# Four stacked attention layers with a feed-forward block over four sequences

A Trainium2 kernel in Tile, and a series of changes to it. Each change is traced through the code, then its result is given.

The kernel keeps four sequences of 1024 rows by 256 features in SBUF and updates them in place through four layers, the first two in units of four heads. In one `step`, TensorE computes the maxima scores of one unit (`Max0`, `Max1`) and the weight scores of the unit before it (`Sum0`, `Lin1`, `Win1`). The negated maxima are transposed and added into spare rows of `qT`, so that the score matmuls subtract them, and `settle` divides the weighted sums by the sum held in column `DH`. Normalising, projecting, the feed-forward block and the output projection run as generators, which `Job` paces by shares of a step. Tile orders the engines by the traced accesses; the three `qks` buffers and the slots of each tag bound how much can be live at once.

## The inputs

The reference program's inputs, by name, type and shape:

~~~text
x: float32 [4, 1024, 256]
ctx_1024: float32 [4, 77, 256]
fside_Bx16xSxS2_0: float32 [4, 16, 1024, 77]
mask_Bx16xSxS2_bk0: bool [4, 16, 1024, 77]
L0_xattn_w_qkv: float32 [256, 768]
L0_xattn_b_qkv: float32 [768]
L0_xattn_w_ckv: float32 [256, 512]
L0_xattn_b_ckv: float32 [512]
L0_xattn_g1: float32 [256]
L0_xattn_be1: float32 [256]
L0_xattn_g2: float32 [256]
L0_xattn_be2: float32 [256]
L0_xattn_gf: float32 [256]
L0_xattn_bf: float32 [256]
L0_xattn_w1: float32 [256, 1024]
L0_xattn_b1: float32 [1024]
L0_xattn_w2: float32 [1024, 256]
L0_xattn_b2: float32 [256]
L1_xattn_norm_w: float32 [256]
L1_xattn_Wq: float32 [256, 256]
L1_xattn_Wkv: float32 [256, 512]
L1_xattn_Wqf: float32 [16, 16]
L1_xattn_Wkf: float32 [16, 16]
L1_xattn_Wwin: float32 [256, 512]
L1_xattn_Wout: float32 [512, 256]
L2_xattn_Wq: float32 [256, 256]
L2_xattn_bq: float32 [256]
L2_xattn_Wk: float32 [256, 256]
L2_xattn_bk: float32 [256]
L2_xattn_Wv: float32 [256, 256]
L2_xattn_bv: float32 [256]
L2_xattn_Wo: float32 [256, 256]
L2_xattn_bo: float32 [256]
L2_xattn_gamma: float32 [256]
L2_xattn_beta: float32 [256]
L3_xattn_wq: float32 [256, 1024]
L3_xattn_wk: float32 [256, 1024]
L3_xattn_wv: float32 [256, 1024]
L3_xattn_wo: float32 [1024, 256]
L3_xattn_norm_w: float32 [256]
~~~

## The kernel

This version passes the check below. Parts that the changes do not touch are left out, as marked.

~~~python
from contextlib import ExitStack
import numpy as np
import concourse.bass as bass
import concourse.tile as tile
from concourse import mybir
from concourse.masks import make_identity
from concourse._compat import with_exitstack
F32 = mybir.dt.float32
U8 = mybir.dt.uint8
BF16 = mybir.dt.bfloat16
AF = mybir.ActivationFunctionType
ALU = mybir.AluOpType
AX = mybir.AxisListType
P = 128
NB, T, D, S = 4, 1024, 256, 77
H, DH, FF = 16, 16, 1024
NT = T // P
HP = 32
HH = H // 2
WIN = 64
HK = H * S
VW, VX = DH + 1, HP - DH - 1
NEG = -1.0e30
SC = 0.25
@with_exitstack
def tile_xattn_seq(ctx: ExitStack, tc: tile.TileContext, d: dict, out: bass.AP):
    nc = tc.nc
    cpool = ctx.enter_context(tc.tile_pool(name="const", bufs=1))
    wpool = ctx.enter_context(tc.tile_pool(name="weights", bufs=1))
    small = ctx.enter_context(tc.tile_pool(name="small", bufs=2))
    first = ExitStack()
    work = first.enter_context(tc.tile_pool(name="work", bufs=2))
    big = ctx.enter_context(tc.tile_pool(name="big", bufs=2, space=bass.MemoryType.PSUM))
    sm = ctx.enter_context(tc.tile_pool(name="sm", bufs=3, space=bass.MemoryType.PSUM))
    pvp = ctx.enter_context(tc.tile_pool(name="pv", bufs=1, space=bass.MemoryType.PSUM))
    put = [0.0]
    def mm(o, lhsT, rhs, start=True, stop=True, **kw):
        n = 1
        for k in rhs.shape[1:]:
# ... lines 40 to 42 left out
    ident = cpool.tile([P, P], F32, name="ident")
    make_identity(nc, ident)
    xs = []
    ctxT = cpool.tile([P, NB, 2, S], F32, name="ctxT")
    def load_x(b):
        xb = cpool.tile([P, NT, D], F32, name=f"x{b}")
# ... lines 49 to 54 left out
    def load_ctx(b):
        ct = small.tile([S, D], F32, name="ct", tag="sT")
        nc.sync.dma_start(out=ct, in_=d["ctx_1024"][b])
        pt = sm.tile([P, 2, S], F32, name="pt", tag="sm")
# ... lines 59 to 61 left out
    def load_plain(w_sb, w_dram):
        nc.sync.dma_start(out=w_sb, in_=w_dram.rearrange("(c p) n -> p c n", p=P))
    def load_padded(w_sb, w_dram):
        st = small.tile([P, 2, D], F32, name="st", tag="sT")
# ... lines 66 to 71 left out
    def load_cols(col, v_dram):
        nc.sync.dma_start(out=col, in_=v_dram.rearrange("(c p) -> p c", p=P))
    def load_row(t_sb, v_dram):
        nc.sync.dma_start(out=t_sb, in_=v_dram.partition_broadcast(t_sb.shape[0]))
# ... lines 76 to 78 left out
    def load_cols_of(*keys):
        for key, n in keys:
            cols[key] = cpool.tile([P, n], F32, name="c_" + key)
            load_cols(cols[key], d[key])
    load_cols_of(("L0_xattn_g1", 2), ("L0_xattn_be1", 2))
    low = cpool.tile([P, 1], F32, name="low")
    nc.gpsimd.memset(low, NEG)
    nhalf = cpool.tile([P, NT], F32, name="nhalf")
    nc.gpsimd.memset(nhalf, -0.5)
    onecol = cpool.tile([P, 1], F32, name="onecol")
# ... lines 89 to 92 left out
    def plain_pair(name):
        w = wpool.tile([P, 2048], F32, name=name, tag="s1")
        return w[:, 0:1024].rearrange("p (k c n) -> p k c n", k=2, c=2)
    wqk0 = plain_pair("wqk0")
    load_plain(wqk0[:, 0], d["L0_xattn_w_qkv"][:, 0:256])
    bqk0 = cpool.tile([P, 4], F32, name="bqk0")
    load_cols(bqk0, d["L0_xattn_b_qkv"][0:512])
    load_plain(wqk0[:, 1], d["L0_xattn_w_qkv"][:, 256:512])
    s2 = wpool.tile([P, 2048], F32, name="s2", tag="s2")
# ... lines 102 to 107 left out
    bck0 = cpool.tile([P, 2], F32, name="bck0")
    load_cols(bck0, d["L0_xattn_b_ckv"][0:256])
    qks = [work.tile([P, 2, T + S], F32, name=f"qk{i}", tag=f"qk{i}", bufs=1) for i in range(3)]
    def clear(qk):
        nc.gpsimd.memset(qk, 0.0)
        nc.scalar.activation(qk[:, 1, :], qk[:, 1, :], AF.Identity, bias=onecol, scale=1.0)
    zrow = cpool.tile([4, P], F32, name="zrow")
    nc.gpsimd.memset(zrow, 0.0)
    rows = {}
    def row_tile(key, tag, v_dram, n=P):
        rows[key] = wpool.tile([P, D], F32, name="r_" + key, tag=tag)
        load_row(rows[key][:n], v_dram)
# ... lines 120 to 124 left out
    ctn = work.tile([S, NB - 1, D], F32, name="ctn", tag="hT", bufs=3)
# ... lines 126 to 128 left out
    w2s = wpool.tile([P, 2, 2, D], F32, name="w2s", tag="s3")
# ... lines 130 to 134 left out
    def load3(key, pool, tag, **kw):
        l3[key] = pool.tile([P, 2 if key in ("wk", "wv") else 8, 1024 if key in ("wk", "wv") else D],
                            F32, name="l3" + key, tag=tag, **kw)
        load_plain(l3[key], d["L3_" + key])
    load3("wk", wpool, "s4")
    for b in range(2, NB):
        load_x(b)
    load3("wq", work, "y", bufs=1)
    def other_contexts():
        for b in range(1, NB):
            pt = sm.tile([P, 2, S], F32, name="pt", tag="sm")
            for c in range(2):
                nc.tensor.transpose(pt[:, c, :], ctn[:, b - 1, c * P : c * P + P], ident[:S, :S])
            nc.vector.tensor_copy(ctxT[:, b], pt)
            yield
    ffw = {}
    whole = []
    def load_w1():
        ffw[1] = wpool.tile([P, 2, FF], F32, name="w1", tag="s3")
        load_plain(ffw[1], d["L0_xattn_w1"])
    def load_w2():
        row_tile("b2", "r5", d["L0_xattn_b2"])
        ffw[2] = wpool.tile([P, 8, D], F32, name="w2", tag="s4")
        load_plain(ffw[2], d["L0_xattn_w2"])
# ... lines 159 to 162 left out
    identb = cpool.tile([P, P], BF16, name="identb")
    maskd = work.tile([P, 4, P], BF16, name="maskd", tag="maskd", bufs=1)
    maskw = work.tile([P, 2, P + WIN], BF16, name="maskw", tag="maskw", bufs=1)
    hsel = work.tile([P, HH], F32, name="hsel", tag="hsel", bufs=1)
    hsel4 = work.tile([P, 4], F32, name="hsel4", tag="hsel4", bufs=1)
    mrow = [work.tile([P, 4, P], F32, name=f"mrow{i}", tag=f"mrow{i}", bufs=1) for i in range(2)]
    mpart = [work.tile([P, 4, 4, 3], F32, name=f"mpart{i}", tag=f"mpart{i}", bufs=1) for i in range(2)]
    vas = [work.tile([P, NT, HH * VW + VX], F32, name=f"va{i}", tag=f"va{i}", bufs=1) for i in range(2)]
    vcs = [work.tile([S, H * VW + VX], F32, name=f"vc{i}", tag=f"vc{i}", bufs=1) for i in range(2)]
    def first_constants():
        clear(qks[0])
        for m in mpart:
            nc.gpsimd.memset(m, NEG)
        nc.gpsimd.tensor_copy(identb, ident)
        nc.gpsimd.memset(maskd, 0.0)
        nc.gpsimd.affine_select(
            out=maskd, in_=maskd, compare_op=ALU.is_ge, fill=NEG, base=0,
            pattern=[[0, 4], [-1, P]], channel_multiplier=1,
        )
# ... lines 182 to 185 left out
    def head_masks():
# ... lines 187 to 195 left out
        nc.vector.tensor_reduce(
            hsel4, hsel.rearrange("p (g e) -> p e g", e=4), axis=AX.X, op=ALU.add
        )
    def later_constants():
# ... lines 200 to 202 left out
        yield
        nc.gpsimd.memset(maskw, 0.0)
        nc.gpsimd.affine_select(
            out=maskw, in_=maskw, compare_op=ALU.is_ge, fill=NEG, base=WIN,
            pattern=[[0, 2], [-1, P + WIN]], channel_multiplier=1,
        )
        nc.gpsimd.affine_select(
            out=maskw, in_=maskw, compare_op=ALU.is_ge, fill=NEG, base=0,
            pattern=[[0, 2], [1, P + WIN]], channel_multiplier=-1,
        )
        nc.gpsimd.memset(maskw[:, 0, 0:WIN], NEG)
        yield
    def heads_of(v):
        n = v.shape[-1] // VW * VW
        v = v[..., 0:n]
        names = "p t (h r) -> p t h r" if len(v.shape) == 3 else "p (h r) -> p h r"
        return v.rearrange(names, r=VW)[..., 0:DH]
    def inv_std(rs, mv, eps, rms):
        if rms:
            nc.gpsimd.tensor_tensor(rs, mv[:, :, 0], mv[:, :, 0], ALU.mult)
            nc.gpsimd.tensor_tensor(rs, rs, mv[:, :, 1], ALU.add)
            nc.gpsimd.tensor_scalar_add(rs, rs, eps)
        else:
            nc.gpsimd.tensor_scalar_add(rs, mv[:, :, 1], eps)
        nc.gpsimd.tensor_tensor(rs, rs, nhalf, ALU.pow)
    def stats_job(res, src_of, eps, rms):
        st = small.tile([P, NT, 6], F32, name="st6", tag="st6")
        mv = small.tile([P, NT, 2], F32, name="mv", tag="mv", bufs=3)
        rs = small.tile([P, NT], F32, name="rs", tag="rs", bufs=3)
# ... lines 232 to 250 left out
    def to_features(xT, src_of, mv, rs, g, be):
        for q in range(2):
            xn = []
            for t in range(4 * q, 4 * q + 4):
# ... lines 255 to 257 left out
                xt = small.tile([P, D], F32, name="xn", tag="xn", bufs=4)
# ... lines 259 to 262 left out
            for c in range(2):
                pt = sm.tile([P, 4, P], F32, name="ptx", tag="sm")
# ... lines 265 to 277 left out
    def project_eight(st, w, half, xT, bias, n):
        for q in range(T // n):
            pp = sm.tile([P, n], F32, name="pp", tag="sm")
            for c in range(2):
                mm(
                    pp, w[:, c, P * half : P * half + P], xT[:, c, n * q : n * q + n],
                    start=(c == 0), stop=(c == 1),
                )
            o = st[:, n * q : n * q + n]
            if bias is None:
                nc.scalar.copy(o, pp)
            else:
                nc.scalar.activation(o, pp, AF.Identity, bias=bias, scale=1.0)
            yield
    def spread(dst, st, g):
        for j in range(4):
            r = slice(64 * g + DH * j, 64 * g + DH * j + DH)
            nc.sync.dma_start(out=dst[HP * j : HP * j + DH], in_=st[r, :])
    def stage():
        return [
            work.tile([P, NT, P], F32, name="st8", tag="lw", bufs=4).rearrange("p t n -> p (t n)")
            for _ in range(2)
        ]
    def project_values(dst, xT, w, col0, brow):
        for q in range(4):
            pv = sm.tile([P, 2, P], F32, name="ppv", tag="sm")
# ... lines 304 to 320 left out
    def context_values(b, w, brow):
        v = vcs[b % 2]
        pv = sm.tile([S, D], F32, name="pvc", tag="sm")
# ... lines 324 to 333 left out
    def normalise(pv, dst_of, eps):
        n = pv.shape[1]
        rec = small.tile([P, n], F32, name="rec", tag="rec", bufs=4)
# ... lines 337 to 342 left out
    def defer(gaps, fn):
        later.append([gaps, fn])
    class Job:
        def __init__(self, gen, n, a=0.0, b=1.0, rest=False, us=0.0):
            self.gen, self.n, self.a, self.b, self.did, self.rest = gen, n, a, b, 0, rest
            self.us = us
        def late(self, share):
            want = self.n * min(1.0, max(0.0, (share - self.a) / (self.b - self.a)))
            return want - self.did
        def piece(self):
            self.did += 1
            return next(self.gen, StopIteration) is not StopIteration
# ... lines 355 to 384 left out
    def flush():
        while pending:
            pending.pop(0)()
        while later:
            gap(0.0, ())
# ... lines 390 to 398 left out
    def pair_tile():
        return big.tile([P, 2, 512], F32, name="ps", tag="big")
    def step(items, jobs):
        bursts = []
        behind = 0
        for m, t in items:
            cols = max(i.cols for i in (m, t) if i)
            if m and t:
                for p in range(2):
                    bursts.append(((m, p), (t, 1 - p), p and t, 1, cols, p * behind))
            else:
                one = m or t
                bursts.append(((one, 0), (one, 1), t, 2, cols, behind if t else 0))
            if t:
                behind = t.cols
        work = sum(j.n * j.us for j in jobs)
        if work:
            reads = [0.3 + n * (0.1 + c / 455.0) - f / 600.0 for *_, n, c, f in bursts]
            lo, hi = -3.0, 30.0
            for _ in range(40):
                more = (lo + hi) / 2
                if sum(max(0.0, r + more) for r in reads) > work:
                    hi = more
                else:
                    lo = more
            needs = [max(0.0, r + lo) for r in reads]
        else:
            needs = [max(160.0, 140 + n * c - 0.8 * f) for *_, n, c, f in bursts]
        total, at, left = sum(needs), 0.0, 0.0
        for (*parts, t, _, _, _), need in zip(bursts, needs):
            burst([(i, p, pair_tile()) for i, p in parts])
            if t and pending:
                pending.pop(0)()
            at += need
            left += need
            was = put[0]
            gap(at / total, jobs)
            fill(at / total, jobs, was + left)
            left -= put[0] - was
            if t:
                pending.append(t.sums)
        for j in jobs:
            j.end()
    def rows_of(j):
        return slice(HP * j, HP * j + HP)
    def maxima_into(qT, q0, m):
        pm = sm.tile([P, 4, P], F32, name="pm", tag="sm")
        for i in range(4):
            nc.tensor.transpose(pm[:, i, :], m[:, i, :], ident)
        qs = qT[:, q0 : q0 + 512]
        nc.vector.tensor_tensor(qs, pm.rearrange("p i n -> p (i n)"), qs, ALU.add)
    def extra_of(m):
        return m.rearrange("p i (j r) -> p i j r", r=HP)[:, :, :, DH]
    def settle(pv, dst_of, eps, then=None):
        sT = small.tile([P, 512], F32, name="sT", tag="sT")
        nc.scalar.copy(sT, pv)
        def rest():
            pt = sm.tile([P, 4, 4, HP], F32, name="pt4", tag="sm")
            for i in range(4):
                nc.tensor.transpose(
                    pt[:, i].rearrange("p j r -> p (j r)"), sT[:, P * i : P * i + P], ident
                )
            rec = small.tile([P, 4, 4], F32, name="rec4", tag="rec4")
            if eps is None:
                nc.vector.reciprocal(rec, pt[:, :, :, DH])
            else:
                nc.vector.tensor_scalar(rec, pt[:, :, :, DH], eps, None, ALU.add)
                nc.vector.reciprocal(rec, rec)
            nc.vector.tensor_tensor(
                dst_of() if callable(dst_of) else dst_of, pt[:, :, :, 0:DH], rec.unsqueeze(3).to_broadcast([P, 4, 4, DH]), ALU.mult
            )
            if then:
                then()
        defer(1, rest)
    sums_in = {}
    class Max0:
        def __init__(self, u, segs, last):
            self.u, self.segs, self.last, self.own = u, segs, last, None
            if isinstance(segs, int):
                self.own = segs
# ... lines 479 to 482 left out
        def matmuls(self, p, ps):
            u = self.u
            heads = tuple(enumerate((2 * p, 2 * p + 1)))
            rounds, o = [], 0
            for t, _, k0, k1 in self.segs:
                qs = slice(P * t, P * t + P)
                rounds.append([
                    ((ps[:, i, o : o + k1 - k0], u["qT"][rows_of(j), qs],
                      u["kT"][rows_of(j), k0:k1]), dict(start=(o == 0), stop=True))
                    for i, j in heads
                ])
                o += k1 - k0
            if self.own is not None:
                rounds.append([
                    ((ps[:, i], identb, maskd.rearrange("p k n -> p (k n)")),
                     dict(start=False, stop=True))
                    for i in range(2)
                ])
# ... lines 501 to 522 left out
                def into():
                    maxima_into(u["qT"], 512 * bl, m)
                    u["maxed"].add(bl)
# ... lines 526 to 531 left out
    def maxima0(u):
        return [Max0(u, segs, {4: 0, 10: 1}.get(i)) for i, segs in enumerate(MAX0)]
    class Sum0:
        def __init__(self, u, bl, kts, last):
            self.u, self.bl, self.kts, self.last = u, bl, kts, last
            self.n = S if kts[0] < 0 else P
# ... lines 538 to 557 left out
        def take(self, p, ps):
            if self.pe is None:
                self.pe = work.tile([P, 4, 512], F32, name="pe", tag="pe")
# ... lines 561 to 569 left out
        def sums(self):
            u, bl, n = self.u, self.bl, self.n
            quad = u["quad"]
            if self.kts[0] < 0:
                sums_in[0] = pvp.tile([P, 512], F32, name="pv0", tag="pv")
            pv = sums_in[0]
            for kt, a, q, w in self.places():
                for j in range(4):
# ... lines 578 to 581 left out
                    mm(
                        pv[rows_of(j), q : q + w], lv[:, 0:HP], self.pe[:n, j, a : a + w],
                        start=(kt < 0), stop=self.last, skip_group_check=True,
                    )
            if self.last:
                got = []
                def ao():
                    t = small.tile([P, 768], F32, name="ao", tag="ao", bufs=1)
                    got.append(t[:, 0 : 16 * DH])
                    return got[0].rearrange("p (t j r) -> p t j r", t=4, r=DH)
                x = xs[u["b"]]
                xh = x[:, 4 * bl : 4 * bl + 4, 64 * quad : 64 * quad + 64]
                def add():
                    nc.gpsimd.tensor_tensor(xh, xh, got[0].rearrange("p (t n) -> p t n", t=4), ALU.add)
                settle(pv, ao, None, add)
    def weights0(u):
        return [
            Sum0(u, bl, kts, kts == (4 * bl + 2,)) for bl in range(2)
            for kts in ((-1,), *((kt,) for kt in range(4 * bl + 1)), (4 * bl + 1, 4 * bl + 3), (4 * bl + 2,))
        ]
    shared = {}
    made = []
    def new_unit(b, quad):
        qk = qks[len(made) % 3]
        made.append(quad)
        nc.sync.dma_start(
            out=qk[DH::HP, 0, 0:T].rearrange("p (i n) -> p i n", n=P),
            in_=zrow.unsqueeze(1).to_broadcast([4, NT, P]),
        )
        return dict(b=b, quad=quad, qT=qk[:, 0, :], kT=qk[:, 1, :], maxed=set())
    def heads0(b, half, dst):
        def begin(quad):
            u = dst[0, b, quad] = new_unit(b, quad)
            u["va"], u["vc"] = vas[half], vcs[b % 2]
            spread(u["kT"][:, 0:S], shared["kc", b][:, half, :], quad % 2)
            return u["qT"], u["kT"][:, S:]
        sts = stage()
        to = begin(2 * half)
        xT = shared["xT0", b]
        for k in range(2):
            yield from project_eight(
                sts[k], wqk0[:, k], half, xT, bqk0[:, 2 * k + half : 2 * k + half + 1], D
            )
            spread(to[k][:, 0:T], sts[k], 0)
        to = begin(2 * half + 1)
        for k in range(2):
            spread(to[k][:, 0:T], sts[k], 1)
        yield
    def stats0(b):
        res = shared["st0", b] = []
        yield from stats_job(res, lambda t: xs[b][:, t, :], 1e-5, False)
    def features0(b):
        xT = shared["xT0", b] = work.tile([P, 2, T], F32, name="xT0", tag="xT")
# ... lines 635 to 637 left out
        )
    def values0(b, half):
        yield from project_values(vas[half], shared["xT0", b], wv0, P * half, rows["bv0"])
    def context0(b):
        pk = sm.tile([P, 2, S], F32, name="pk", tag="sm")
# ... lines 643 to 648 left out
        kc = shared["kc", b] = work.tile([P, 2, S], F32, name="kc", tag="kc", bufs=1)
# ... lines 650 to 655 left out
    def ffn_norms(b):
        x = xs[b]
        y = shared["y", b] = work.tile([P, NT, D], F32, name="y", tag="y", bufs=1)
        res = []
        yield from stats_job(res, lambda t: x[:, t, :], 1e-5, False)
        mv, rs = res
        for t in range(NT):
            normed(y[:, t, :], x[:, t, :], mv, rs, t)
            nc.gpsimd.tensor_tensor(y[:, t, :], y[:, t, :], rows["g2"], ALU.mult)
            nc.gpsimd.tensor_tensor(y[:, t, :], y[:, t, :], rows["be2"], ALU.add)
            yield
        res = shared["sty", b] = []
        yield from stats_job(res, lambda t: y[:, t, :], 1e-5, False)
    def ffn_features(b):
        y = shared["y", b]
        yT = shared["yT", b] = work.tile([P, 2, T], F32, name="yT", tag="xT")
        mv, rs = shared["sty", b]
        yield from to_features(
            yT, lambda t: y[:, t, :], mv, rs, cols["L0_xattn_gf"], cols["L0_xattn_bf"]
        )
    def ffn(b):
        x, yT = xs[b], shared["yT", b]
        hs = {}
        for q in range(5):
            for half in range(2):
                if q < 4:
                    h = hs[q, half] = work.tile([P, 4, D], F32, name="hT", tag="hT", bufs=3)
                    for f in range(4):
                        ph = sm.tile([P, D], F32, name="ph", tag="sm")
                        fs = slice(P * (4 * half + f), P * (4 * half + f + 1))
                        for c in range(2):
                            mm(
                                ph, ffw[1][:, c, fs], yT[:, c, D * q : D * q + D],
                                start=(c == 0), stop=(c == 1),
                            )
                        nc.vector.tensor_scalar(
                            h[:, f, :], ph,
                            cols["L0_xattn_b1"][:, 4 * half + f : 4 * half + f + 1], None, ALU.add,
                        )
                        if half and f == 3:
                            for k in range(2):
                                nc.scalar.activation(hs[q, k], hs[q, k], AF.Gelu)
                        yield
                if q and half == 0:
                    h2 = [hs.pop((q - 1, k)) for k in range(2)]
                    for i in range(2):
                        xq = x[:, 2 * q - 2 + i, :]
                        n = D if whole else P
                        for a in range(0, D, n):
                            po = sm.tile([P, n], F32, name="po", tag="sm")
                            for f in range(8):
                                mm(
                                    po, h2[f // 4][:, f % 4, P * i : P * i + P],
                                    ffw[2][:, f, a : a + n], start=(f == 0), stop=(f == 7),
                                )
                            nc.vector.tensor_tensor(xq[:, a : a + n], po, xq[:, a : a + n], ALU.add)
                            if a + n == D:
                                nc.gpsimd.tensor_tensor(xq, xq, rows["b2"], ALU.add)
                            for _ in range(n // 64):
                                yield
    NS = NB * S
    dram = ctx.enter_context(tc.tile_pool(name="dram", bufs=1, space=bass.MemoryType.DRAM))
    kept_k = dram.tile([P, 2, 4, NS], F32, name="kept_k")
    kept_g = dram.tile([P, 2, 8, 2, NS], F32, name="kept_g")
    kept_u = dram.tile([NB, H, S, D], F32, name="kept_u")
    HALF, DIAG = HH * S * P, S * P + DH
    kept_v = dram.tile([NB, 2, HH * DIAG], F32, name="kept_v")
    stg = wpool.tile([P, 1024], F32, name="stg", tag="s7")
    turn = [0]
    places = [stg]
    def more_places():
        places[1:] = stage()
# ... lines 728 to 737 left out
    def of_contexts(w, o):
        pk = sm.tile([P, NB, S], F32, name="pk", tag="sm")
# ... lines 740 to 742 left out
    def values2():
# ... lines 744 to 750 left out
        for b in range(NB):
            pk = sm.tile([S, D], F32, name="pk", tag="sm")
# ... lines 753 to 775 left out
    def folded(dst, pairs, act):
        for heads, lhs, rhs in pairs:
            for at, lo in ((0, 0), (P, P), (NS - P, 2 * P)):
                hi = at + P
                us = place(2, 512).rearrange("p (e n) -> p e n", e=2)
                pu = [sm.tile([P, D], F32, name="pu", tag="sm") for _ in range(2)]
# ... lines 782 to 794 left out
    def heads3(key):
        kv = shared[key] = [
            work.tile([P, 3, NS], F32, name="kv3", tag="hT", bufs=3) for _ in range(3)
# ... lines 798 to 801 left out
    def keys3():
        for f in range(8):
            for c in range(2):
                pg = [sm.tile([P, NS], F32, name="pg", tag="sm") for _ in range(2)]
# ... lines 806 to 828 left out
    def load_wout():
        l1["wout"] = wpool.tile([P, 4, D], F32, name="wout", tag="s7")
        load_plain(l1["wout"], d["L1_xattn_Wout"])
    def feature_weights():
        wf = small.tile([DH, 2, 4, HP], F32, name="wf", tag="sT")
# ... lines 834 to 839 left out
        pf = sm.tile([P, P], F32, name="pf", tag="sm")
        wf2 = wf.rearrange("p i j r -> p i (j r)")
        mm(pf, wf2[:, 0, :], wf2[:, 1, :])
        l1["wf"] = cpool.tile([P, P], F32, name="wfd")
# ... lines 844 to 847 left out
    def load1():
        w = plain_pair("w1q")
        l1["wq"], l1["wwk"] = w[:, 0], w[:, 1]
        w = wpool.tile([P, 2048], F32, name="w1v", tag="s2")
        l1["wk"] = w[:, 0:1024].rearrange("p (c n) -> p c n", c=2)
        l1["wv"] = w[:, 1024:1536].rearrange("p (c n) -> p c n", c=2)
        l1["wwv"] = w[:, 1536:2048].rearrange("p (c n) -> p c n", c=2)
        load_padded(l1["wk"], d["L1_xattn_Wkv"][:, 0:256])
        load_plain(l1["wq"], d["L1_xattn_Wq"])
        load_plain(l1["wwk"], d["L1_xattn_Wwin"][:, 0:256])
        load_plain(l1["wv"], d["L1_xattn_Wkv"][:, 256:512])
        load_plain(l1["wwv"], d["L1_xattn_Wwin"][:, 256:512])
    class Max1:
        cols = 384
        def __init__(self, u, w):
            self.u, self.w = u, w
        def matmuls(self, p, ps):
            u, w = self.u, self.w
            rounds = []
            for i in range(2):
                t = 2 * w + i
                cuts = ((P * t - WIN, P * t + P, 0),) if t else ((0, WIN, 0), (0, P, WIN))
                for k0, k1, o in cuts:
                    rounds.append([
                        ((ps[:, e, 256 * i + o : 256 * i + o + k1 - k0],
                          u["qT"][rows_of(j), P * t : P * t + P], u["kT"][rows_of(j), k0:k1]),
                         dict(start=not rounds, stop=True))
                        for e, j in enumerate((2 * p, 2 * p + 1))
                    ])
            return rounds
        def take(self, p, ps):
            u, w = self.u, self.w
            bl, o = divmod(2 * w, 4)
            m = mrow[bl]
            mo = extra_of(m)[:, o : o + 2, 2 * p : 2 * p + 2].rearrange("p i j -> p j i")
            n = P + WIN
            v = small.tile([P, 4 * n], F32, name="ms", tag="ao", bufs=1)
            v = v.rearrange("p (j i n) -> p j i n", j=2, n=n)
            nc.vector.tensor_tensor(
                v, ps.rearrange("p j (i n) -> p j i n", i=2)[:, :, :, 0:n],
                (maskw[:, 1:2] if w else maskw).unsqueeze(1).to_broadcast([P, 2, 2, n]), ALU.add,
            )
            nc.vector.tensor_reduce(mo, v, axis=AX.X, op=ALU.max, negate=True)
            if w % 2 and p:
                def into():
                    maxima_into(u["qT"], 512 * bl, m)
                    u["maxed"].add(bl)
                defer(1, into)
    def head_cols(u, key, bl):
# ... lines 897 to 900 left out
    class Lin1:
        cols = 512
        def __init__(self, u, bl):
            self.u, self.bl, self.pe = u, bl, None
        def matmuls(self, p, ps):
            u = self.u
            q = slice(512 * self.bl, 512 * self.bl + 512)
            return [[
                ((ps[:S, i, :], shared["kf", u["b"]][rows_of(j), u["quad"], :], u["qT"][rows_of(j), q]), {})
                for i, j in enumerate((2 * p, 2 * p + 1))
            ]]
        def take(self, p, ps):
            if self.pe is None:
                self.pe = work.tile([P, 4, 512], F32, name="pel", tag="pe")
# ... lines 915 to 917 left out
        def sums(self):
            u = self.u
            pv = pvp.tile([P, 512], F32, name="pvl", tag="pv")
# ... lines 921 to 926 left out
    class Win1:
        cols = 384
        def __init__(self, u, w):
            self.u, self.w, self.pe = u, w, None
# ... lines 931 to 941 left out
        def take(self, p, ps):
            if self.pe is None:
                self.pe = work.tile([P, 4, 2, 256], F32, name="pew", tag="pe")
# ... lines 945 to 959 left out
        def sums(self):
            u, w = self.u, self.w
            bl, quad = w // 2, u["quad"]
            if w % 2 == 0:
                sums_in[0] = pvp.tile([P, 512], F32, name="pvw", tag="pv")
            pv = sums_in[0]
            def add(kt, o, cut, first):
                for j in range(4):
                    mm(
                        pv[rows_of(j), o : o + cut.stop - cut.start],
                        u["va"][:, kt, VW * (4 * (quad % 2) + j) :][:, 0:HP],
                        self.pe[:, j, kt % 2, cut],
                        start=first, stop=False, skip_group_check=True,
                    )
# ... lines 974 to 976 left out
            if w == 1:
                keep = u["edge"] = work.tile([P, 4, WIN], F32, name="edge", tag="edge")
                nc.gpsimd.tensor_copy(keep, self.pe[:, :, 1, P : P + WIN])
            if w == 2:
                for j in range(4):
                    mm(
                        pv[rows_of(j), 0:WIN],
                        u["va"][:, 3, VW * (4 * (quad % 2) + j) :][:, 0:HP],
                        u["edge"][:, j, :], start=False, stop=False, skip_group_check=True,
                    )
            if w % 2:
                settle(pv, head_cols(u, "win", bl), None)
    def weights1(u):
        if (u["b"], u["quad"]) == (NB - 1, 2):
            w = wpool.tile([P, 2048], F32, name="lw3", tag="s1")
            w = w.rearrange("p (k t n) -> p k t n", k=2, n=P)
            shared["lin", NB - 1, 1], shared["win", NB - 1, 1] = w[:, 0], w[:, 1]
        elif u["quad"] % 2 == 0:
            for key in ("lin", "win"):
                shared[key, u["b"], u["quad"] // 2] = work.tile(
# ... lines 997 to 999 left out
    def heads1(b, half, dst):
        def begin(quad):
            u = dst[1, b, quad] = new_unit(b, quad)
            u["va"], u["vc"] = vas[half], vcs[b % 2]
            return u["qT"], u["kT"]
        if b == 0:
            sts = shared["st8", 0, half]
        else:
            y = work.tile([P, NT, D], F32, name="st8", tag="y", bufs=1)
            y = y.rearrange("p t n -> p (t n)")
            sts = [y[:, T * k : T * k + T] for k in range(2)]
        xT = shared["xT1", b]
        yield from project_eight(sts[0], l1["wq"], half, xT, None, 512)
        to = begin(2 * half)
        spread(to[0][:, 0:T], sts[0], 0)
        yield from project_eight(sts[1], l1["wwk"], half, xT, None, 512)
        spread(to[1][:, 0:T], sts[1], 0)
        to = begin(2 * half + 1)
        for k in range(2):
            spread(to[k][:, 0:T], sts[k], 1)
        yield
    def stats1(b):
        res = shared["st1", b] = []
        yield from stats_job(res, lambda t: xs[b][:, t, :], 1e-6, True)
    def features1(b):
        xT = shared["xT1", b] = work.tile([P, 2, T], F32, name="xT1", tag="xT")
        rs = shared["st1", b][1]
        yield from to_features(
            xT, lambda t: xs[b][:, t, :], None, rs, cols["L1_xattn_norm_w"], None
        )
    def values1(b, half):
        yield from project_values(vas[half], shared["xT1", b], l1["wwv"], P * half, None)
    def context1(b):
        pk = sm.tile([P, 4, S], F32, name="pk1", tag="sm")
        for g in range(4):
            for c in range(2):
                mm(
                    pk[:, g, :], l1["wk"][:, c, P * g : P * g + P], ctxT[:, b, c, :],
                    start=(c == 0), stop=(c == 1),
                )
        kx = work.tile([P, 4, S], F32, name="kx", tag="kx", bufs=1)
        nc.vector.tensor_copy(kx, pk)
        yield
        context_values(b, l1["wv"], None)
        yield
        pk = sm.tile([P, 4, S], F32, name="pkf", tag="sm")
        mm(pk.rearrange("p g s -> p (g s)"), l1["wf"], kx.rearrange("p g s -> p (g s)"))
        kf = work.tile([P, 4, S], F32, name="kf", tag="kf")
        nc.vector.tensor_copy(kf, pk)
        shared["kf", b] = kf
        yield
    def combine1(b, half):
        x = xs[b]
        lin, win = shared["lin", b, half], shared["win", b, half]
        for q in range(4):
            pt = sm.tile([P, 4, P], F32, name="ptc", tag="sm")
            for i in range(2):
                for k, src in enumerate((lin, win)):
                    nc.tensor.transpose(pt[:, 2 * i + k, :], src[:, 2 * q + i, :], ident)
            ct = small.tile([P, 4, P], F32, name="cT", tag="sT")
            nc.scalar.copy(ct, pt)
            yield
            yield
            po = sm.tile([P, 2, D], F32, name="po1", tag="sm")
            for i in range(2):
                for k in range(2):
                    mm(
                        po[:, i, :], ct[:, 2 * i + k, :], l1["wout"][:, 2 * k + half, :],
                        start=(k == 0), stop=(k == 1),
                    )
            xq = x[:, 2 * q : 2 * q + 2, :]
            nc.vector.tensor_tensor(xq, po, xq, ALU.add)
            yield
    NC = -(-HK // P)
    HSIZE = HK - P * (NC - 1)
    def rows_in(c):
        return P if c < NC - 1 else HSIZE
    def turned(s, group, pT):
        n = min(4, NC - 4 * group)
        ps = sm.tile([P, 4, P], F32, name="psT", tag="sm")
# ... lines 1080 to 1083 left out
    def new_scores():
        s = late.tile([P, P * NC], F32, name="s", tag="s", bufs=4)
        nc.gpsimd.memset(s[:, HK:], 0.0)
        return s
    def load2():
        w = wpool.tile([P, 2, 2, D], F32, name="w2q", tag="s3")
        for i, key in enumerate(("L2_Wq_t", "L2_Wo_t")):
            l2[key[3:5]] = w[:, i]
            load_plain(w[:, i], d[key])
        row_tile("bo", "r2", d["L2_xattn_bo"])
        row_tile("gamma", "r3", d["L2_xattn_gamma"])
        row_tile("beta", "r4", d["L2_xattn_beta"])
    def load_folded(b):
        U = late.tile([P, NC, D], F32, name="U3", tag="qu")
# ... lines 1098 to 1104 left out
    def loads2(b):
        V = late.tile([P, NC, D], F32, name="V2", tag="qu").rearrange("p c n -> p (c n)")
        V = V[:, 0 : (NC + 1) * P].rearrange("p (c n) -> p c n", n=P)
# ... lines 1108 to 1121 left out
    def half_rows(e):
        return slice(64 * e, 64 * e + 64)
    def prep2(b):
        x = xs[b]
        xT = late.tile([P, 2, T], F32, name="xT2", tag="xT")
        yield from to_features(xT, lambda i: x[:, i, :], None, None, None, None)
        qT = late.tile([P, 2, T], F32, name="qT2", tag="gs")
        for o in range(2):
            for q in range(2):
                pp = sm.tile([P, 512], F32, name="pp2", tag="sm")
# ... lines 1132 to 1143 left out
    def load_sides(i):
        b, t = divmod(i, NT)
        side = late.tile([P, HK + HK // 4], F32, name="side", tag="side")
# ... lines 1147 to 1150 left out
    def slot2(i, tiles, at, gap2):
# ... lines 1152 to 1183 left out
        if p5:
            xt = xs[p5["b"]][:, p5["t"], :]
            po = pvp.tile([P, D], F32, name="po2", tag="pv")
# ... lines 1187 to 1189 left out
        if p4:
            V = shared["v2", p4["b"]]
            pv = sm.tile([P, 2, P], F32, name="pvT", tag="sm")
# ... lines 1193 to 1196 left out
            oT = p4["oT"] = late.tile([P, 2, P], F32, name="oT", tag="oT")
            nc.scalar.copy(oT, pv)
        if a:
            nm = a["nm"] = small.tile([P, H], F32, name="nm", tag="m16")
# ... lines 1201 to 1204 left out
        if p3:
            pT = p3["pT"] = late.tile([P, NC, P], F32, name="pT", tag="pT", bufs=3)
# ... lines 1207 to 1212 left out
        if p1:
            s3 = p1["s"][:, 0:HK].rearrange("p (h k) -> p h k", k=S)
            den = small.tile([P, H], F32, name="den", tag="den")
# ... lines 1216 to 1220 left out
    def norm2(b):
# ... lines 1222 to 1225 left out
        away = small.tile([P, NT], F32, name="away", tag="away")
# ... lines 1227 to 1236 left out
    def stats3(b):
        res = shared["st3", b] = []
        yield from stats_job(res, lambda t: xs[b][:, t, :], 1e-6, True)
    def features3(b):
        xT = shared["xT3", b] = late.tile([P, 2, T], F32, name="xT3", tag="xT")
# ... lines 1242 to 1245 left out
    def loads3(b):
        G = late.tile([P, 2, 8, 2, S], F32, name="G3", tag="gs")
# ... lines 1248 to 1253 left out
    def slot3(i, tiles, at, gap2):
        a, p2 = None, tiles.get(i - 2)
        if i < NB * NT:
            b, t = divmod(i, NT)
            a = tiles[i] = dict(b=b, t=t)
            G, _ = shared["b3", b]
            xT = shared["xT3", b]
            s = a["s"] = new_scores()
            m = small.tile([P, H], F32, name="m3", tag="m16")
        if p2:
            pT = late.tile([P, NC, P], F32, name="pT", tag="pT", bufs=3)
# ... lines 1265 to 1286 left out
        if a:
            nc.scalar.activation(s[:, 0:HK], s[:, 0:HK], AF.Exp)
            s3 = s[:, 0:HK].rearrange("p (h k) -> p h k", k=S)
            den = small.tile([P, H], F32, name="den", tag="den")
# ... lines 1291 to 1295 left out
        if p2:
            U = shared["b3", p2["b"]][1]
            xt = xs[p2["b"]][:, p2["t"], :]
            po = pvp.tile([P, D], F32, name="po3", tag="pv")
# ... lines 1300 to 1311 left out
    live = {}
    def keep(key, gen):
        if key not in live:
            live[key] = gen()
        return live[key]
    def jobs0(b, quad):
# ... lines 1318 to 1341 left out
        if quad == 1:
            j.append(Job(values0(b, 1), 4, 0.15, 0.95, us=0.85))
            j.append(Job(keep(("h0", b, 1), lambda: heads0(b, 1, units)), 8, 0.0, 0.85, us=0.85))
            if b:
                j.append(Job(ffn_norms(b - 1), 24, 0.2, 1.0))
        if quad == 2:
            if b:
                j.append(Job(ffn_features(b - 1), 8, 0.0, 0.35))
            if b + 1 < NB:
                j.append(Job(features0(b + 1), 8, 0.62, 1.0))
            else:
                j.append(Job(stats1(0), 8, 0.0, 0.5))
                j.append(Job(features1(0), 8, 0.62, 1.0))
        if quad == 3:
            if b + 1 < NB:
                j.append(Job(values0(b + 1, 0), 4, 0.15, 0.9, us=0.85))
                j.append(Job(context0(b + 1), 2, 0.0, 0.4, us=0.9))
                j.append(Job(keep(("h0", b + 1, 0), lambda: heads0(b + 1, 0, units)), 8, 0.15, 0.85, us=0.85))
            else:
                j.append(Job(context1(0), 3, 0.3, 0.5))
                j.append(Job(values1(0, 0), 4, 0.4, 0.95, us=0.85))
                j.append(Job(keep(("h1", 0, 0), lambda: heads1(0, 0, units)), 4, 0.45, 0.85, us=1.7))
        for fb, n, a, last in (
            (b - 1, 15, 0.4, 0) if quad == 2 else (b - 1, 11, 0.0, 0) if quad == 3 else
            (b - 2, 24, 0.0, 0) if quad == 0 else (b - 2, 14, 0.0, 1),
        ):
            if fb >= 0:
                j.append(Job(keep(("ffn", fb), lambda: ffn(fb)), n, a, 0.97, last, us=0.85))
        return j
    def jobs1(b, quad):
        j = []
        h = 4 * b + quad
        if h <= 1:
            j.append(Job(keep(("ffn", 2), None), (22, 16)[h], 0.0, 1.0, h == 1))
        if h == 1:
            j.append(Job(ffn_norms(3), 24, 0.2, 1.0))
        if h == 2:
            j.append(Job(ffn_features(3), 8, 0.0, 0.3))
        if 2 <= h <= 5:
            j.append(Job(keep(("ffn", 3), lambda: ffn(3)), (17, 12, 17, 18)[h - 2],
                         0.35 if h == 2 else 0.0, 1.0, h == 5))
        if quad % 2 == 0:
            j.append(Job(keep(("h1", b, quad // 2), None), 1, 0.0, 0.01, True))
        if quad < 2:
            j.append(Job(keep(("h1", b, 1), lambda: heads1(b, 1, units)), 2,
                         0.0 if quad else 0.2, 0.75 if quad else 0.95))
        if quad == 1:
            j.append(Job(values1(b, 1), 4, 0.15, 0.95))
        if b + 1 < NB:
            if quad == 1:
                j.append(Job(stats1(b + 1), 8, 0.0, 0.8))
            if quad == 2:
                j.append(Job(features1(b + 1), 8, *((0.35, 0.65) if h == 2 else (0.0, 0.5))))
            if quad == 3:
                j.append(Job(context1(b + 1), 3, 0.0, 0.3))
                j.append(Job(values1(b + 1, 0), 4, 0.2, 0.95))
            if quad > 1:
                j.append(Job(keep(("h1", b + 1, 0), lambda: heads1(b + 1, 0, units)), 2,
                             0.0 if quad == 3 else 0.7 if h == 2 else 0.55, 0.75 if quad == 3 else 1.0))
        cb, half, n, a, last = (
            (b - 1, 0, 8, 0.0, 1), (b - 1, 1, 4, 0.4, 0), (b - 1, 1, 8, 0.0, 1), (b, 0, 4, 0.4, 0)
        )[quad]
        if cb >= 0:
            j.append(Job(keep(("comb", cb, half), lambda: combine1(cb, half)), n, a, 1.0, last))
        return j
    def pair_up(ms, ts):
        out, ms = [], list(ms)
        for t in ts:
            out.append((ms.pop(0) if ms and not isinstance(t, Lin1) else None, t))
        return out + [(m, None) for m in ms]
    run(stats0(0))
    first_constants()
    head_masks()
    next(keep("c00", lambda: context0(0)))
    run(features0(0))
    run4 = keep(("h0", 0, 0), lambda: heads0(0, 0, units))
    for _ in range(8):
        next(run4)
    prev = []
    for b in range(NB):
        for quad in range(4):
# ... lines 1423 to 1431 left out
            if (b, quad) == (3, 3):
                load1()
                shared["st8", 0, 0] = stage()
            u = units[0, b, quad]
            step(pair_up(maxima0(u), prev), jobs0(b, quad))
            prev = weights0(u)
    shared["st8", 0, 1] = stage()
    whole.append(True)
    for b in range(NB):
        for quad in range(4):
            u = units[1, b, quad]
            step(pair_up([Max1(u, w) for w in range(4)], prev), jobs1(b, quad))
            prev = weights1(u)
            if (b, quad) == (1, 1):
                load2()
    step(
        pair_up([], prev),
        [Job(keep(("comb", 3, 0), None), 8, 0.0, 1.0, True)],
# ... lines 1450 to 1452 left out
    late = ctx.enter_context(tc.tile_pool(name="late", bufs=2))
    kb = shared["k2"] = late.tile([P, 2, 4, NB, S], F32, name="kb", tag="kb", bufs=1)
# ... lines 1455 to 1458 left out
    def slots(slot, lag, jobs_of, ending=None):
# ... lines 1460 to 1462 left out
            def gap2(share):
                for j in jobs:
                    j.run(share / NT)
# ... lines 1466 to 1471 left out
        def rest():
            for i in range(NB * NT, NB * NT + lag):
                slot(i, tiles, 0, lambda share: None)
                yield
        return rest()
# ... lines 1477 to 1500 left out
def kernel(**inputs):
# ... lines 1502 to 1517 left out
    d = {
        k: nc.dram_tensor(f"in_{k}", v.shape, mybir.dt.from_np(v.dtype), kind="ExternalInput").ap()
        for k, v in a.items()
    }
    out = nc.dram_tensor("out", (NB, T, D), F32, kind="ExternalOutput").ap()
# ... lines 1523 to 1527 left out
~~~

## The check

Each version is built for the chip and then run in the instruction-level simulator with its race detector on. The run must end, and the outputs must be finite and agree with the reference within bounds. A version can fail by a data race (a PSUM bank conflict among them), a semaphore race, a deadlock, NaN or inf, wrong values, a read of memory that it has not written, or a refusal by the build. The simulator fills memory that was never written with NaN and refuses most reads of bytes that still belong to an earlier tile. Tile gives a tile its slot at its first write; tiles of one tag take their slots in the order in which the code first writes them, while other ready work may be reordered; a deadlock over slots is found when the kernel is built.

## Change 1, to the kernel above

This one passes the check and is taken as given; some later changes start from it.

~~~diff
--- before.py
+++ after.py
@@ -880,14 +880,10 @@
             bl, o = divmod(2 * w, 4)
             m = mrow[bl]
             mo = extra_of(m)[:, o : o + 2, 2 * p : 2 * p + 2].rearrange("p i j -> p j i")
-            n = P + WIN
-            v = small.tile([P, 4 * n], F32, name="ms", tag="ao", bufs=1)
-            v = v.rearrange("p (j i n) -> p j i n", j=2, n=n)
-            nc.vector.tensor_tensor(
-                v, ps.rearrange("p j (i n) -> p j i n", i=2)[:, :, :, 0:n],
-                (maskw[:, 1:2] if w else maskw).unsqueeze(1).to_broadcast([P, 2, 2, n]), ALU.add,
+            nc.vector.tensor_reduce(
+                mo, ps.rearrange("p j (i n) -> p j i n", i=2)[:, :, :, 0 : P + WIN],
+                axis=AX.X, op=ALU.max, negate=True,
             )
-            nc.vector.tensor_reduce(mo, v, axis=AX.X, op=ALU.max, negate=True)
             if w % 2 and p:
                 def into():
                     maxima_into(u["qT"], 512 * bl, m)
@@ -1372,37 +1368,37 @@
         j = []
         h = 4 * b + quad
         if h <= 1:
-            j.append(Job(keep(("ffn", 2), None), (22, 16)[h], 0.0, 1.0, h == 1))
+            j.append(Job(keep(("ffn", 2), None), (22, 16)[h], 0.0, 1.0, h == 1, us=0.85))
         if h == 1:
             j.append(Job(ffn_norms(3), 24, 0.2, 1.0))
         if h == 2:
             j.append(Job(ffn_features(3), 8, 0.0, 0.3))
         if 2 <= h <= 5:
             j.append(Job(keep(("ffn", 3), lambda: ffn(3)), (17, 12, 17, 18)[h - 2],
-                         0.35 if h == 2 else 0.0, 1.0, h == 5))
+                         0.35 if h == 2 else 0.0, 1.0, h == 5, us=0.85))
         if quad % 2 == 0:
             j.append(Job(keep(("h1", b, quad // 2), None), 1, 0.0, 0.01, True))
         if quad < 2:
             j.append(Job(keep(("h1", b, 1), lambda: heads1(b, 1, units)), 2,
-                         0.0 if quad else 0.2, 0.75 if quad else 0.95))
+                         0.0 if quad else 0.2, 0.75 if quad else 0.95, us=1.7))
         if quad == 1:
-            j.append(Job(values1(b, 1), 4, 0.15, 0.95))
+            j.append(Job(values1(b, 1), 4, 0.15, 0.95, us=0.85))
         if b + 1 < NB:
             if quad == 1:
                 j.append(Job(stats1(b + 1), 8, 0.0, 0.8))
             if quad == 2:
                 j.append(Job(features1(b + 1), 8, *((0.35, 0.65) if h == 2 else (0.0, 0.5))))
             if quad == 3:
-                j.append(Job(context1(b + 1), 3, 0.0, 0.3))
-                j.append(Job(values1(b + 1, 0), 4, 0.2, 0.95))
+                j.append(Job(context1(b + 1), 3, 0.0, 0.3, us=0.85))
+                j.append(Job(values1(b + 1, 0), 4, 0.2, 0.95, us=0.85))
             if quad > 1:
                 j.append(Job(keep(("h1", b + 1, 0), lambda: heads1(b + 1, 0, units)), 2,
-                             0.0 if quad == 3 else 0.7 if h == 2 else 0.55, 0.75 if quad == 3 else 1.0))
+                             0.0 if quad == 3 else 0.7 if h == 2 else 0.55, 0.75 if quad == 3 else 1.0, us=1.7))
         cb, half, n, a, last = (
             (b - 1, 0, 8, 0.0, 1), (b - 1, 1, 4, 0.4, 0), (b - 1, 1, 8, 0.0, 1), (b, 0, 4, 0.4, 0)
         )[quad]
         if cb >= 0:
-            j.append(Job(keep(("comb", cb, half), lambda: combine1(cb, half)), n, a, 1.0, last))
+            j.append(Job(keep(("comb", cb, half), lambda: combine1(cb, half)), n, a, 1.0, last, us=0.75))
         return j
     def pair_up(ms, ts):
         out, ms = [], list(ms)
~~~

## Change 2, to the kernel above

~~~diff
--- before.py
+++ after.py
@@ -465,7 +465,7 @@
                 nc.vector.tensor_scalar(rec, pt[:, :, :, DH], eps, None, ALU.add)
                 nc.vector.reciprocal(rec, rec)
             nc.vector.tensor_tensor(
-                dst_of() if callable(dst_of) else dst_of, pt[:, :, :, 0:DH], rec.unsqueeze(3).to_broadcast([P, 4, 4, DH]), ALU.mult
+                dst_of, pt[:, :, :, 0:DH], rec.unsqueeze(3).to_broadcast([P, 4, 4, DH]), ALU.mult
             )
             if then:
                 then()
@@ -584,15 +584,12 @@
                         start=(kt < 0), stop=self.last, skip_group_check=True,
                     )
             if self.last:
-                got = []
-                def ao():
-                    t = small.tile([P, 768], F32, name="ao", tag="ao", bufs=1)
-                    got.append(t[:, 0 : 16 * DH])
-                    return got[0].rearrange("p (t j r) -> p t j r", t=4, r=DH)
+                ao = small.tile([P, 768], F32, name="ao", tag="ao", bufs=1)
+                ao = ao[:, 0 : 16 * DH].rearrange("p (t j r) -> p t j r", t=4, r=DH)
                 x = xs[u["b"]]
                 xh = x[:, 4 * bl : 4 * bl + 4, 64 * quad : 64 * quad + 64]
                 def add():
-                    nc.gpsimd.tensor_tensor(xh, xh, got[0].rearrange("p (t n) -> p t n", t=4), ALU.add)
+                    nc.gpsimd.tensor_tensor(xh, xh, ao.rearrange("p t j r -> p t (j r)"), ALU.add)
                 settle(pv, ao, None, add)
     def weights0(u):
         return [
@@ -1391,13 +1388,13 @@
             if quad == 1:
                 j.append(Job(stats1(b + 1), 8, 0.0, 0.8))
             if quad == 2:
-                j.append(Job(features1(b + 1), 8, *((0.35, 0.65) if h == 2 else (0.0, 0.5))))
+                j.append(Job(features1(b + 1), 8, 0.0, 0.5))
             if quad == 3:
                 j.append(Job(context1(b + 1), 3, 0.0, 0.3))
                 j.append(Job(values1(b + 1, 0), 4, 0.2, 0.95))
             if quad > 1:
                 j.append(Job(keep(("h1", b + 1, 0), lambda: heads1(b + 1, 0, units)), 2,
-                             0.0 if quad == 3 else 0.7 if h == 2 else 0.55, 0.75 if quad == 3 else 1.0))
+                             0.0 if quad == 3 else 0.55, 0.75 if quad == 3 else 1.0))
         cb, half, n, a, last = (
             (b - 1, 0, 8, 0.0, 1), (b - 1, 1, 4, 0.4, 0), (b - 1, 1, 8, 0.0, 1), (b, 0, 4, 0.4, 0)
         )[quad]
~~~

The change creates `ao` in `Sum0.sums` rather than inside the deferred step, and gives `features1` and `heads1` the same shares in every batch. Two things are to be checked: whether `ao` and `ms` take the single slot of tag `ao` in an order that always frees it, and whether `ffn_features(3)` and `features1(1)` can share the four `xn` slots without either waiting on the other.

`ao` is now made in `sums`, but its first write is the `tensor_tensor` in `rest`, and `then()` traces its reader `add` directly after. `ms` is written and then read by the next `tensor_reduce`. A slot is taken at first write, so each tenant's last read is traced before the next tenant's first write; tag `ao` closes.

At `h == 2`, `ffn_features(3)` has eight pieces over 0.0 to 0.3 and `features1(1)` eight over 0.0 to 0.5. In `to_features` a `q` group makes four `xn` tiles, and both passes of `for c in range(2)` read all four; four pieces cover that group. A group so needs all of `bufs=4`.

Starting together, the two jobs can each have a group open. A group whose four tiles are made holds every slot, and the other group's first tile needs a fifth. A slot returns only after its group's `c = 1` pass, here traced behind the other group's transposes. Neither group can finish, and the build finds a deadlock.

Verdict: it deadlocks.

Result: the version deadlocked.

~~~text
DeadlockException: Deadlock detected!
Tile xn_9334 (needed by I-9335, InstTensorScalarPtr from kernel.py::246) is waiting for a slot of tag 'xn' (without tag= or offset=, a tile's tag is its name) of pool 'small' (bufs=4); all of that tag's slots are held by xn_9306, xn_9308, xn_9310, xn_9312.
If the tiles on a line above must be live at the same time, raise bufs= for their tag or give some of them another tag.
  line 1520, in kernel: with tile.TileContext(nc) as tc:
~~~

## Change 3, on top of change 1

~~~diff
--- before.py
+++ after.py
@@ -880,10 +880,14 @@
             bl, o = divmod(2 * w, 4)
             m = mrow[bl]
             mo = extra_of(m)[:, o : o + 2, 2 * p : 2 * p + 2].rearrange("p i j -> p j i")
-            nc.vector.tensor_reduce(
-                mo, ps.rearrange("p j (i n) -> p j i n", i=2)[:, :, :, 0 : P + WIN],
-                axis=AX.X, op=ALU.max, negate=True,
+            n = P + WIN
+            v = small.tile([P, 4 * n], F32, name="ms", tag="ao", bufs=1)
+            v = v.rearrange("p (j i n) -> p j i n", j=2, n=n)
+            nc.vector.tensor_tensor(
+                v, ps.rearrange("p j (i n) -> p j i n", i=2)[:, :, :, 0:n],
+                (maskw[:, 1:2] if w else maskw).unsqueeze(1).to_broadcast([P, 2, 2, n]), ALU.add,
             )
+            nc.vector.tensor_reduce(mo, v, axis=AX.X, op=ALU.max, negate=True)
             if w % 2 and p:
                 def into():
                     maxima_into(u["qT"], 512 * bl, m)
@@ -1387,7 +1391,7 @@
             if quad == 1:
                 j.append(Job(stats1(b + 1), 8, 0.0, 0.8))
             if quad == 2:
-                j.append(Job(features1(b + 1), 8, *((0.35, 0.65) if h == 2 else (0.0, 0.5))))
+                j.append(Job(features1(b + 1), 8, 0.0, 0.5))
             if quad == 3:
                 j.append(Job(context1(b + 1), 3, 0.0, 0.3, us=0.85))
                 j.append(Job(values1(b + 1, 0), 4, 0.2, 0.95, us=0.85))
~~~

The change restores the masked copy `ms` in `Max1.take` and lets `features1` run over shares 0.0 to 0.5 in every batch. Two things are to be checked: whether the `xn` tiles of `ffn_features(3)` and `features1(1)` always find a free slot among four, and whether `heads1(1, 0)` reads `xT1` only after `features1(1)` has written the columns it needs.

`xt = small.tile([P, D], F32, name="xn", tag="xn", bufs=4)` stands in a loop of four `t` values, and `pt` has four blocks, filled once for each `c`. A group therefore keeps four tiles until its second pass, which is the whole tag. A call is eight pieces for two groups. At `h == 2`, `ffn_features(3)` is due over 0.0 to 0.3 and, with this diff, `features1(1)` over 0.0 to 0.5, so a group of each can be open at once.

A group that has made its four `xn` tiles leaves no slot for the other. The next `xn` write waits for a release. The first group's tiles are released after its second pass, which is traced behind the other group's transposes. The other group's transposes wait for its own `xn` tiles, which have no slot. The circle has no exit.

`heads1(1, 0)` starts at 0.7, past the 0.5 at which `features1(1)` is due, so that read is in order. The `xn` circle alone makes the build stop with a deadlock.

Verdict: it deadlocks.

Result: the version deadlocked.

~~~text
DeadlockException: Deadlock detected!
Tile xn_9328 (needed by I-9329, InstTensorScalarPtr from kernel.py::246) is waiting for a slot of tag 'xn' (without tag= or offset=, a tile's tag is its name) of pool 'small' (bufs=4); all of that tag's slots are held by xn_9306, xn_9308, xn_9310, xn_9312.
If the tiles on a line above must be live at the same time, raise bufs= for their tag or give some of them another tag.
  line 1523, in kernel: with tile.TileContext(nc) as tc:
~~~

## Change 4, to the kernel above

~~~diff
--- before.py
+++ after.py
@@ -1371,38 +1371,33 @@
     def jobs1(b, quad):
         j = []
         h = 4 * b + quad
-        if h <= 1:
-            j.append(Job(keep(("ffn", 2), None), (22, 16)[h], 0.0, 1.0, h == 1))
+        if h == 0:
+            j.append(Job(keep(("ffn", 2), None), 24, 0.0, 1.0))
         if h == 1:
+            j.append(Job(keep(("ffn", 2), None), 14, 0.0, 1.0, True))
             j.append(Job(ffn_norms(3), 24, 0.2, 1.0))
         if h == 2:
-            j.append(Job(ffn_features(3), 8, 0.0, 0.3))
+            j.append(Job(ffn_features(3), 8, 0.0, 0.5))
         if 2 <= h <= 5:
-            j.append(Job(keep(("ffn", 3), lambda: ffn(3)), (17, 12, 17, 18)[h - 2],
-                         0.35 if h == 2 else 0.0, 1.0, h == 5))
+            j.append(Job(keep(("ffn", 3), lambda: ffn(3)), (14, 11, 25, 14)[h - 2],
+                         0.6 if h == 2 else 0.0, 1.0, h == 5))
         if quad % 2 == 0:
             j.append(Job(keep(("h1", b, quad // 2), None), 1, 0.0, 0.01, True))
-        if quad < 2:
-            j.append(Job(keep(("h1", b, 1), lambda: heads1(b, 1, units)), 2,
-                         0.0 if quad else 0.2, 0.75 if quad else 0.95))
         if quad == 1:
-            j.append(Job(values1(b, 1), 4, 0.15, 0.95))
-        if b + 1 < NB:
-            if quad == 1:
-                j.append(Job(stats1(b + 1), 8, 0.0, 0.8))
-            if quad == 2:
-                j.append(Job(features1(b + 1), 8, *((0.35, 0.65) if h == 2 else (0.0, 0.5))))
-            if quad == 3:
-                j.append(Job(context1(b + 1), 3, 0.0, 0.3))
-                j.append(Job(values1(b + 1, 0), 4, 0.2, 0.95))
-            if quad > 1:
-                j.append(Job(keep(("h1", b + 1, 0), lambda: heads1(b + 1, 0, units)), 2,
-                             0.0 if quad == 3 else 0.7 if h == 2 else 0.55, 0.75 if quad == 3 else 1.0))
-        cb, half, n, a, last = (
-            (b - 1, 0, 8, 0.0, 1), (b - 1, 1, 4, 0.4, 0), (b - 1, 1, 8, 0.0, 1), (b, 0, 4, 0.4, 0)
+            j.append(Job(keep(("h1", b, 1), lambda: heads1(b, 1, units)), 4, 0.0, 0.75))
+            j.append(Job(values1(b, 1), 4, 0.25, 0.95))
+        if quad == 2 and b + 1 < NB:
+            j.append(Job(stats1(b + 1), 8, 0.0, 0.6))
+            j.append(Job(features1(b + 1), 8, 0.65, 1.0))
+        if quad == 3 and b + 1 < NB:
+            j.append(Job(context1(b + 1), 3, 0.0, 0.3))
+            j.append(Job(values1(b + 1, 0), 4, 0.25, 0.9))
+            j.append(Job(keep(("h1", b + 1, 0), lambda: heads1(b + 1, 0, units)), 4, 0.1, 0.75))
+        cb, half, a, last = (
+            (b - 1, 0, 0.0, 1), (b - 1, 1, 0.4, 0), (b - 1, 1, 0.0, 1), (b, 0, 0.4, 0)
         )[quad]
         if cb >= 0:
-            j.append(Job(keep(("comb", cb, half), lambda: combine1(cb, half)), n, a, 1.0, last))
+            j.append(Job(keep(("comb", cb, half), lambda: combine1(cb, half)), 6, a, 1.0, last))
         return j
     def pair_up(ms, ts):
         out, ms = [], list(ms)
@@ -1446,7 +1441,7 @@
                 load2()
     step(
         pair_up([], prev),
-        [Job(keep(("comb", 3, 0), None), 8, 0.0, 1.0, True)],
+        [Job(keep(("comb", 3, 0), None), 6, 0.0, 1.0, True)],
     )
     flush()
     first.close()
~~~

The change regroups `jobs1`, running each `heads1` four pieces in one step, moving `stats1` beside `features1`, and resizing the `ffn` and `combine1` jobs. Two things are to be checked: whether `stats1`, `features1`, `values1` and `heads1` still run so that each reads finished tiles, and whether `combine1` reads `lin` and `win` only after `settle` has written those columns.

In quad 2, `stats1(b + 1)` spans 0.0 to 0.6 and `features1(b + 1)` 0.65 to 1.0, so `shared["st1", b][1]` is filled when it is read. `values1(b + 1, 0)` and `heads1(b + 1, 0)` run in quad 3, a step after `xT1` is complete. The third piece of `heads1` calls `begin`: in quad 1 for unit `4b + 2`, in quad 3 for `4b + 4`. The `qks` entry belonged to the unit three earlier, whose weights ran one step before. At `h == 2`, `ffn_features(3)` ends at 0.5, before `features1(1)` needs `xn` slots. The `ffn(3)` pieces, 14 + 11 + 25 + 14, make its 64 yields.

`combine1(b, 0)` starts at share 0.4 of quad 3. Quad 1's weights are the `prev` of quad 2; the last `sums` is popped at quad 3's first weight burst, and `defer(1, rest)` follows in a nearby gap. `combine1(b, 1)` has the same 0.4 in the next batch's quad 1, after quad 3's weights in quad 0. Two jobs of 6 cover its 12 yields, so it reads settled columns.

Verdict: it passes the check.

Result: the version passed the check.

## Change 5, on top of change 1

~~~diff
--- before.py
+++ after.py
@@ -465,7 +465,7 @@
                 nc.vector.tensor_scalar(rec, pt[:, :, :, DH], eps, None, ALU.add)
                 nc.vector.reciprocal(rec, rec)
             nc.vector.tensor_tensor(
-                dst_of() if callable(dst_of) else dst_of, pt[:, :, :, 0:DH], rec.unsqueeze(3).to_broadcast([P, 4, 4, DH]), ALU.mult
+                dst_of, pt[:, :, :, 0:DH], rec.unsqueeze(3).to_broadcast([P, 4, 4, DH]), ALU.mult
             )
             if then:
                 then()
@@ -584,15 +584,12 @@
                         start=(kt < 0), stop=self.last, skip_group_check=True,
                     )
             if self.last:
-                got = []
-                def ao():
-                    t = small.tile([P, 768], F32, name="ao", tag="ao", bufs=1)
-                    got.append(t[:, 0 : 16 * DH])
-                    return got[0].rearrange("p (t j r) -> p t j r", t=4, r=DH)
+                ao = small.tile([P, 768], F32, name="ao", tag="ao", bufs=1)
+                ao = ao[:, 0 : 16 * DH].rearrange("p (t j r) -> p t j r", t=4, r=DH)
                 x = xs[u["b"]]
                 xh = x[:, 4 * bl : 4 * bl + 4, 64 * quad : 64 * quad + 64]
                 def add():
-                    nc.gpsimd.tensor_tensor(xh, xh, got[0].rearrange("p (t n) -> p t n", t=4), ALU.add)
+                    nc.gpsimd.tensor_tensor(xh, xh, ao.rearrange("p t j r -> p t (j r)"), ALU.add)
                 settle(pv, ao, None, add)
     def weights0(u):
         return [
@@ -880,10 +877,14 @@
             bl, o = divmod(2 * w, 4)
             m = mrow[bl]
             mo = extra_of(m)[:, o : o + 2, 2 * p : 2 * p + 2].rearrange("p i j -> p j i")
-            nc.vector.tensor_reduce(
-                mo, ps.rearrange("p j (i n) -> p j i n", i=2)[:, :, :, 0 : P + WIN],
-                axis=AX.X, op=ALU.max, negate=True,
+            n = P + WIN
+            v = small.tile([P, 4 * n], F32, name="ms", tag="ao", bufs=1)
+            v = v.rearrange("p (j i n) -> p j i n", j=2, n=n)
+            nc.vector.tensor_tensor(
+                v, ps.rearrange("p j (i n) -> p j i n", i=2)[:, :, :, 0:n],
+                (maskw[:, 1:2] if w else maskw).unsqueeze(1).to_broadcast([P, 2, 2, n]), ALU.add,
             )
+            nc.vector.tensor_reduce(mo, v, axis=AX.X, op=ALU.max, negate=True)
             if w % 2 and p:
                 def into():
                     maxima_into(u["qT"], 512 * bl, m)
@@ -1393,7 +1394,7 @@
                 j.append(Job(values1(b + 1, 0), 4, 0.2, 0.95, us=0.85))
             if quad > 1:
                 j.append(Job(keep(("h1", b + 1, 0), lambda: heads1(b + 1, 0, units)), 2,
-                             0.0 if quad == 3 else 0.7 if h == 2 else 0.55, 0.75 if quad == 3 else 1.0, us=1.7))
+                             0.0 if quad == 3 else 0.55, 0.75 if quad == 3 else 1.0, us=1.7))
         cb, half, n, a, last = (
             (b - 1, 0, 8, 0.0, 1), (b - 1, 1, 4, 0.4, 0), (b - 1, 1, 8, 0.0, 1), (b, 0, 4, 0.4, 0)
         )[quad]
~~~

The change restores `ms` in `Max1.take`, creates `ao` in `Sum0.sums` before the deferred step, and starts `heads1(1, 0)` at share 0.55. Two things are to be checked: whether each half of `xT1` is written by `features1(1)` before `project_eight` reads it, and whether `ao` and `ms` take the one slot of tag `ao` in an order that frees it for each.

At `h == 2`, `features1(1)` has eight pieces over 0.35 to 0.65. A group is four pieces and fills 512 columns, since `pt` is `[P, 4, P]`; the first group is due at 0.50 and the second at 0.65. `heads1(1, 0)` has two pieces over 0.55 to 1.0, and `project_eight` with `n = 512` reads columns 0 to 511 in the first and 512 to 1023 in the second. `late` is positive for the first only past 0.55, and passes one piece only past 0.775. Each half is written before it is read. `ffn_features(3)` ends at 0.3, so it has also finished with the `y` slot that `heads1` takes.

`ao` gets its slot at the `tensor_tensor` in `rest`, not at its creation in `sums`, and `add` is traced next through `then()`. `ms` is written and reduced in two consecutive statements of `take`. Each holder of the one slot has its last reader traced before the next holder's first write, so the slot is always freed.

Verdict: it passes the check.

Result: the version passed the check.

## Change 6, on top of change 1

~~~diff
--- before.py
+++ after.py
@@ -880,10 +880,14 @@
             bl, o = divmod(2 * w, 4)
             m = mrow[bl]
             mo = extra_of(m)[:, o : o + 2, 2 * p : 2 * p + 2].rearrange("p i j -> p j i")
-            nc.vector.tensor_reduce(
-                mo, ps.rearrange("p j (i n) -> p j i n", i=2)[:, :, :, 0 : P + WIN],
-                axis=AX.X, op=ALU.max, negate=True,
+            n = P + WIN
+            v = small.tile([P, 4 * n], F32, name="ms", tag="ao", bufs=1)
+            v = v.rearrange("p (j i n) -> p j i n", j=2, n=n)
+            nc.vector.tensor_tensor(
+                v, ps.rearrange("p j (i n) -> p j i n", i=2)[:, :, :, 0:n],
+                (maskw[:, 1:2] if w else maskw).unsqueeze(1).to_broadcast([P, 2, 2, n]), ALU.add,
             )
+            nc.vector.tensor_reduce(mo, v, axis=AX.X, op=ALU.max, negate=True)
             if w % 2 and p:
                 def into():
                     maxima_into(u["qT"], 512 * bl, m)
@@ -1004,12 +1008,11 @@
             y = work.tile([P, NT, D], F32, name="st8", tag="y", bufs=1)
             y = y.rearrange("p t n -> p (t n)")
             sts = [y[:, T * k : T * k + T] for k in range(2)]
+        to = begin(2 * half)
         xT = shared["xT1", b]
-        yield from project_eight(sts[0], l1["wq"], half, xT, None, 512)
-        to = begin(2 * half)
-        spread(to[0][:, 0:T], sts[0], 0)
-        yield from project_eight(sts[1], l1["wwk"], half, xT, None, 512)
-        spread(to[1][:, 0:T], sts[1], 0)
+        for k, w in enumerate((l1["wq"], l1["wwk"])):
+            yield from project_eight(sts[k], w, half, xT, None, 512)
+            spread(to[k][:, 0:T], sts[k], 0)
         to = begin(2 * half + 1)
         for k in range(2):
             spread(to[k][:, 0:T], sts[k], 1)
~~~

The change restores `ms` in `Max1.take` and calls `begin(2 * half)` in `heads1` before the first projection rather than after it. Two things are to be checked: whether the `qks` entry whose rows `new_unit` zeroes has no reads still to come from the unit that held it, and whether `ms` and `ao` can alternate in the single slot of tag `ao`.

`new_unit` takes `qks[len(made) % 3]` and zeroes rows `qk[DH::HP, 0, 0:T]`, where `maxima_into` had added the old unit's negated maxima. Layer 0 makes 16 units, so unit `(1, 2, 1)` is number 25 and `(1, 3, 0)` number 28; both take entry 1. In the step of batch 2, quad 2, `prev` is the weights of number 25, and the job of `heads1(3, 0)` runs two pieces over 0.55 to 1.0. `begin` used to stand in its third piece, one step later. It now stands in the first, so the zeroing DMA is traced among those weight bursts.

Tile keeps that traced order, so there is no race, but later window scores lose their maxima. `Win1.sums` saves `u["edge"]` at `w == 1` and adds it to `pv` at `w == 2` for queries 512 to 575. Shifted and unshifted weights meet in one sum, which column `DH` cannot cancel.

`ms` is reduced at once, and `ao` is created, written and added within `rest`, so tag `ao` alternates. The attention output is numerically wrong.

Verdict: it gives wrong values.

Result: the version gave wrong values.

~~~text
output 0 (4, 1024, 256): relative error 3.054e-02 (under 2e-2 is asked for); farthest at (2, 529, 33): 0.5132816433906555 for -0.45030349493026733
~~~
